# Attention with a dense gated block and a top-two mixture of experts

A Trainium2 kernel in raw Bass, and a series of changes to it. Each change is traced through the code, then its result is given.

The kernel normalises 4096 tokens, adds attention and a dense gated block to `X`, and routes every token to two of 16 experts. Expert rows are scattered to `xslot`, and a loop over 79 slot tiles runs in step on five engines: the sync queue loads `RX`, the tensor engine transposes and multiplies, the scalar and vector engines empty PSUM, and the gpsimd queue scatters the results to `ydram`. PSUM banks are shared by phases: in the loop 0 and 1 hold transposes, 2 and 3 the up products, 4 and 5 the transposed gate products, 6 and 7 the down products. Part of the attention, `attend_rows`, is spread over the loop's steps, and the expert rows are added to `X` near its end and after it. Counting semaphores written by hand order the engines, some accesses only through a chain of several engines.

## The inputs

The reference program's inputs, by name, type and shape:

~~~text
L0_attn_x: float32 [16, 256, 128]
L0_attn_Wq: float32 [8, 8]
L0_attn_Wk: float32 [8, 8]
L0_attn_Wv: float32 [8, 8]
L0_ffn_gate_w: float32 [128, 16]
L0_ffn_gate_b: float32 [16]
L0_ffn_w1: float32 [16, 128, 176]
L0_ffn_b1: float32 [16, 176]
L0_ffn_w3: float32 [16, 128, 176]
L0_ffn_b3: float32 [16, 176]
L0_ffn_w2: float32 [16, 176, 128]
L0_ffn_b2: float32 [16, 128]
L0_ffn_sw1: float32 [128, 352]
L0_ffn_sb1: float32 [352]
L0_ffn_sw3: float32 [128, 352]
L0_ffn_sb3: float32 [352]
L0_ffn_sw2: float32 [352, 128]
L0_ffn_sb2: float32 [128]
~~~

## The kernel

This version passes the check below. Parts that the changes do not touch are left out, as marked.

~~~python
import concourse.bass as bass
from concourse import mybir
from contextlib import ExitStack
ALU = mybir.AluOpType
ACT = mybir.ActivationFunctionType
AX = mybir.AxisListType
F32 = mybir.dt.float32
F32R = mybir.dt.float32r
BF16 = mybir.dt.bfloat16
I32 = mybir.dt.int32
U32 = mybir.dt.uint32
P = 128
C, T = 16, 256
N = C * T
NT = N // P
GT = 4
NG = NT // GT
GW = GT * P
QT = 2 * GT
POOLED = (4, 5)
HT = NT // 2
H, D = 16, 8
NE, F = 16, 176
FH = F // 2
FP = 96
SP3 = 112
F2 = 2 * F
SF = 352
SCH = [(0, 128), (128, 128), (256, 96)]
NB = len(SCH)
NS = (2 * N + NE * (P - 1)) // P
UN = 12
HELD = 4
ROW = P + 16
TOK, CWT = P + 1, P + 2
RS = N // P + 1
ND = NS - 2 * N // P
NSL = NE * RS + ND
NZ = NE + ND
CL, NC = 2, NT // 2
YX = 8
DONE = (HT, HT + 8, HT + 12, HT + 14, NT)
LV = len(DONE) + 1
TAIL = tuple((c, 2) for c in range(0, C - 2, 2)) + ((C - 2, 1), (C - 1, 1))
LOOP_ADDS = (0, 1, 2, 3, 4)
TAIL_PE = 5
TAIL_DVE = (6, 7, 8)
ADD_AT = (58, 59, 61, 62, 64, 65, 67, 68, 70, 71, 73, 74, 76, 77, 79, 80, 81, 81, 82, 82)
COVER = tuple((2 * t * P + NE * (P - 1)) // P for t in DONE)
FETCH = {59: 0, 61: 1, 63: 2, 65: 3, 74: 4, 76: 5}
FINAL = {6: 3, 7: 4, 8: 5}
LOOPED = 60
NW = 11
KEPT = 4
RAW = 8
ATT_AT = tuple(3 + 5 * (n // 2) + 2 * (n % 2) for n in range(16))
ATT_LOOP = 8
WP = P - 1
EARLY = ((2, 3), (5, 6))
EG = 7
G_BANK = (4, 7)
PACE_UP = {0: 4, 1: 5, 4: 6, 14: 8, 18: 9, 20: 10, 23: 11, 25: 12, 27: 13, 42: 16, 43: 17, 48: 18, 49: 19, 54: 20, 56: 21, 58: 22, 59: 23, 62: 24}
PACE_Y = {12: 1, 17: 2, 22: 3, 28: 4, 29: 5, 34: 6, 35: 7, 37: 8}
PACE_W = {21: 1, 24: 2, 26: 3, 31: 4, 40: 5, 44: 6, 50: 7, 53: 8, 57: 9, 60: 10}
PACE_Z = {10: 1, 16: 2, 39: 4, 46: 5, 52: 6}
EPS = 1e-5
BIG = 3.0e38
WQ = NE * F2 // NW
NBIAS = NE * F2
K_ID, K_BLK, K_U, K_ONE = 0, 128, 256, 384
K_REV = 512
K_SLOT = K_REV + NE
K_EOFF = K_SLOT + 1
K_TOK = K_EOFF + NE
K_TOK2 = K_TOK + NT
K_PAD = K_TOK2 + NT
K_FOLD = K_PAD + NZ
K_RND = K_FOLD + P
K_STEP = K_RND + LV * NE
K_GW = K_STEP + LV * NE
K_GB = K_GW + NE
K_SB = K_GB + NE
K_HL = K_SB + 2 * NB
K_FIN = K_HL + NE
K_FINB = K_FIN + UN
KW = K_FINB + UN
WARM = 9
NY = 2 * N + NZ * P
class Chain:
    def __init__(self, eng, sem):
        self.eng, self.sem, self.base, self.n = eng, sem, 0, 0
    def did(self, ins):
        ins.then_inc(self.sem, 1)
        self.n += 1
    def sync(self, ins=None):
        if ins is not None:
            self.did(ins)
        self.eng.wait_ge(self.sem, self.base + self.n)
    def turn(self, start, it, per):
        self.base, self.n = start + it * per, 0
    def after(self, total):
        self.base, self.n = 0, total
def build(nc, d):
    ctx = ExitStack()
    with ctx:
        def sb(name, shape, dt=F32):
            return ctx.enter_context(nc.sbuf_tensor(name, shape, dt))
        def sem(name):
            return ctx.enter_context(nc.semaphore(name))
        xslot = nc.dram_tensor("xslot", (NSL * P, ROW), F32).ap()
        ydram = nc.dram_tensor("ydram", (NY, P), F32).ap()
        vdram = nc.dram_tensor("vdram", (1, C * P), F32).ap()
        bdram = nc.dram_tensor("bdram", (2, NBIAS), F32).ap()
# ... lines 114 to 116 left out
        X = sb("X", [P, NT, P])
        XR = sb("XR", [P, NT, ROW])
# ... lines 119 to 165 left out
        fin = sb("fin", [1, len(FINAL) * UN], I32)
        finf = sb("finf", [1, len(FINAL) * UN])
        sS = sb("sS", [P, 2, NB, GW])
        sG = w13l[:].bitcast(F32)[:, 0:2 * NB * GW].rearrange("p (b c w) -> p b c w", b=2, c=NB)
        vS = sb("vS", [C, P])
        def landing(c, w):
            flat, n = (XR[:].rearrange("p t r -> p (t r)"), c) if c < YX else (xnT, c - YX)
            return flat[:, n * 2 * CL * P:(n + w) * 2 * CL * P].rearrange("p (t k e) -> p t k e", k=2, e=P)
        RX = fw[:, 0:UN * ROW].rearrange("p (u r) -> p u r", r=ROW)
        mixed = fz[:, 0:4 * P].rearrange("p (b w) -> p b w", b=2)
        prod_w = prod[:].rearrange("p b w -> p (b w)")
        sg = prod_w[:, 2 * P:2 * P + 2 * F].rearrange("p (b w) -> p b w", b=2)
        ra = prod_w[:, 2 * P + 2 * F:2 * P + 4 * F].rearrange("p (b w) -> p b w", b=2)
        Wk = fw[:, UN * ROW:UN * ROW + (UN + 4) * P]
        yb = Wk[:, 0:UN * P].rearrange("p (u e) -> p u e", e=P)
        raT = Wk[0:FH + 1, UN * P:(UN + 4) * P].rearrange("p (b w) -> p b w", b=2)
        PS = ctx.enter_context(nc.psum_tensor("PS", [P, 8, 512], F32))
        MX, MX2, R1, R2, SUM, CW1, CW2 = range(7)
        ident = kc[:, K_ID:K_ID + P]
        rev_b = kc[:, K_REV:K_REV + NE].rearrange("p (a e) -> p a e", a=1).to_broadcast([P, HT, NE])
        def over_e(col):
            return col.rearrange("p (t a) -> p t a", a=1).to_broadcast([P, HT, NE])
# ... lines 188 to 190 left out
        k_fz, k_bf, k_wbd, k_mbd, k_bh, k_bl, k_keep, k_warm = (sem(n) for n in ("k_fz", "k_bf", "k_wbd", "k_mbd", "k_bh", "k_bl", "k_keep", "k_warm"))
        d_bst, d_bup, d_fill, d_vs, d_vb = (sem(n) for n in ("d_bst", "d_bup", "d_fill", "d_vs", "d_vb"))
        s_var, s_std, s_rs, s_xn, s_xp, s_tp, s_xt = (sem(n) for n in ("s_var", "s_std", "s_rs", "s_xn", "s_xp", "s_tp", "s_xt"))
        s_gl, s_y, s_pr, s_m2 = (sem(n) for n in ("s_gl", "s_y", "s_pr", "s_m2"))
        s_lg, s_dl, s_ds, s_exg, s_exa, s_v, s_vs = (sem(n) for n in ("s_lg", "s_dl", "s_ds", "s_exg", "s_exa", "s_v", "s_vs"))
        s_cum, s_tot, s_rk, s_em, s_idx, s_cw, s_pad, s_sl, s_slt = (
            sem(n) for n in ("s_cum", "s_tot", "s_rk", "s_em", "s_idx", "s_cw", "s_pad", "s_sl", "s_slt"))
        s_up, s_sg, s_si, s_sm, s_z, s_za = (sem(n) for n in ("s_up", "s_sg", "s_si", "s_sm", "s_z", "s_za"))
        s_at, s_ax = sem("s_at"), sem("s_ax")
        r_am, r_ax = sem("r_am"), sem("r_ax")
        k_s1, k_r1 = (sem(n) for n in ("k_s1", "k_r1"))
        d_sc = [[[sem(f"d_sc{k}{h}{q}") for q in range(2)] for h in range(2)] for k in range(2)]
        d_rx = [sem(f"d_rx{u}") for u in range(UN)]
        d_y = [sem(f"d_y{u}") for u in range(UN)]
        r_tp, r_xh, r_xl, r_up, r_sg, r_a, r_at, r_att, r_dn, r_y = (
            sem(n) for n in ("r_tp", "r_xh", "r_xl", "r_up", "r_sg", "r_a", "r_at", "r_att", "r_dn", "r_y"))
        d_yl = [sem(f"d_yl{i}") for i in range(len(TAIL))]
        d_o = sem("d_o")
        r_f, r_fs = sem("r_f"), sem("r_fs")
# ... lines 210 to 217 left out
        def steps(run, between={}):
            for j in range(-1, NS + 4):
                if j in between:
                    between[j]()
                run(j)
        def has(j):
            return 0 <= j < NS
        block = ctx.enter_context(nc.Block(no_gpsimd_drain=True))
        @block.sync
        def _(sp):
            def load_x(g):
                sp.dma_start(X[:, g * GT:(g + 1) * GT, :].rearrange("p (c b) e -> p c (b e)", b=CL),
                             x_v[:, g * GT // CL:(g + 1) * GT // CL, :]).then_inc(l_x[g], 16)
            for g in range(3):
                load_x(g)
# ... lines 233 to 242 left out
            fz_v = fz.rearrange("p (q r) -> p q r", r=ROW)
            sp.dma_start(xs_v[NE * RS:NSL].rearrange("s p r -> p s r"), fz_v[:, NE:NZ, :]).then_inc(d_fill, 16)
            sp.dma_start(w13, d["w13"]).then_inc(l_w13, 16)
            sp.dma_start(w2, d["w2"]).then_inc(l_w2, 16)
# ... lines 247 to 253 left out
            for e in range(NE):
                sp.reg_load(pad, padr[0:1, e:e + 1])
                row = sp.snap(pad, min_val=e * RS * P, max_val=e * RS * P + N)
                sp.dma_start(xslot[bass.ds(row, P), :], fz_v[:, e, :]).then_inc(d_fill, 16)
            sp.wait_ge(d_vs, 16)
            sp.wait_ge(s_idx, 4)
            sp.wait_ge(s_cw, 4)
            sp.dma_start(Vb.rearrange("p c e -> p (c e)"), vdram.to_broadcast([P, C * P])).then_inc(d_vb, 16)
            sp.wait_ge(d_bst, 32)
            sp.wait_ge(d_fill, 16 + 16 * NE)
            sp.dma_start(w13h[WP:P, :].bitcast(F32), bdram[0:1, :]).then_inc(d_bup, 16)
            sp.wait_ge(s_sm, 2 * NB)
            sp.dma_start(w13l[WP:P, :].bitcast(F32), bdram[1:2, :]).then_inc(d_bup, 16)
            def scattered(h):
                for k in range(2):
                    for q in range(2):
                        sp.wait_ge(d_sc[k][h][q], 16 * QT)
            held = [sp.alloc_register(f"slot{v}") for v in range(HELD)]
            def load(j, u, used):
                at = slice(j, j + 1) if isinstance(j, int) else bass.ds(j, 1)
                sp.reg_load(held[u % HELD], emi[1:2, at])
                if used is not None:
                    sp.wait_ge(d_y[u], 16 * used)
                sl = sp.snap(held[u % HELD], min_val=0, max_val=NSL - 1)
                sp.dma_start(RX[:, u, :], xs_v[bass.ds(sl, 1)].rearrange("s p r -> p (s r)")).then_inc(d_rx[u], 16)
# ... lines 279 to 291 left out
            def fetch(i):
                c, w = TAIL[i]
                sp.dma_start(landing(c, w), y_v[:, c * CL:(c + w) * CL, :, :]).then_inc(d_yl[i], 16)
            with sp.Fori(1, LOOPED // UN) as it:
                for u in range(UN):
                    load(it * UN + u, u, it)
            fetch(FETCH[LOOPED - 1])
            for j in range(LOOPED, NS):
                load(j, j % UN, j // UN)
                if j in FETCH:
                    fetch(FETCH[j])
            def landed(i):
                for j in range(NS - UN, COVER[FINAL[i] - 1]):
                    sp.wait_ge(d_y[j % UN], last[i][j])
            def store_added(i):
                c, w = TAIL[i]
                sp.wait_ge(s_l2, 2 * LOOP_ADDS.index(i) + 2)
                sp.dma_start(out_v[:, c:c + w, :],
                             X[:, c * CL:(c + w) * CL, :].rearrange("p (c b) e -> p c (b e)", b=CL)).then_inc(d_o, 16)
            landed(6)
            fetch(6)
            landed(7)
            fetch(7)
# ... lines 315 to 318 left out
            for i in (7, 8):
                c, w = TAIL[i]
                sp.wait_ge(s_f2, TAIL_DVE.index(i) + 1)
                sp.dma_start(out_v[:, c:c + w, :],
                             X[:, c * CL:(c + w) * CL, :].rearrange("p (c b) e -> p c (b e)", b=CL)).then_inc(d_o, 16)
            for j in range(NS - UN, NS):
                sp.wait_ge(d_y[j % UN], 16 * (j // UN + 1))
            sp.wait_ge(d_o, 16 * len(TAIL))
        @block.gpsimd
        def _(pool):
            ch = Chain(pool, cp)
            def gate():
                pool.sem_inc(p_gate, 1)
            ch.sync(pool.memset(keep, 1.0))
            pool.memset(keep[:, :, 0:1], 0.0).then_inc(k_keep, 1)
            pool.memset(fz, 0.0).then_inc(k_fz, 1)
            pool.memset(XR[:, :, CWT + 1:ROW], 0.0)
            pool.memset(XR[:, :, P:P + 1], 1.0)
# ... lines 337 to 348 left out
            pool.tensor_tensor(wbd[:], wbd[:], kc[:, K_BLK:K_BLK + P].rearrange("p (a b) -> p a b", a=1)
                               .to_broadcast([P, 3, P]), ALU.mult).then_inc(k_wbd, 1)
            for g in POOLED:
                pool.wait_ge(s_rs, g // 2 + 1)
                for t in range(g * GT, (g + 1) * GT):
                    ins = pool.tensor_scalar(XR[:, t, 0:P], X[:, t, :], mv[:, t, 0:1], rstd[:, t:t + 1],
                                             ALU.subtract, ALU.mult)
                ins.then_inc(s_xp, 1)
            ch.sync()
            n = 0
# ... lines 359 to 379 left out
            def run(j):
                if has(j - 3):
                    v = (j - 3) % UN
                    pool.wait_ge(r_y, j - 2)
                    gate()
                    pool.indirect_dma_start(ydram, bass.IndirectOffsetOnAxis(ap=RX[:, v, TOK:TOK + 1].bitcast(I32), axis=0),
                                            yb[:, v, :], None).then_inc(d_y[v], 16)
            steps(run)
        @block.vector
        def _(dve):
            ch = Chain(dve, cd)
            def stats(g):
                dve.wait_ge(l_x[g], 16)
                for t in range(g * GT, (g + 1) * GT):
                    ins = dve.bn_stats(st[:, t, :], X[:, t, :])
                ch.sync(ins)
                for t in range(g * GT, (g + 1) * GT):
                    ins = dve.bn_aggr(mv[:, t, :], st[:, t, :])
                ins.then_inc(s_var, 1)
            def invert(q):
                dve.wait_ge(s_std, q + 1)
                v = rstd[:, q * QT:(q + 1) * QT]
                dve.reciprocal(v, v).then_inc(s_rs, 1)
            def norm(g):
                dve.wait_ge(s_rs, g // 2 + 1)
                for t in range(g * GT, (g + 1) * GT):
                    ins = dve.tensor_scalar(XR[:, t, 0:P], X[:, t, :], mv[:, t, 0:1], rstd[:, t:t + 1],
                                            ALU.subtract, ALU.mult)
                ins.then_inc(s_xn, 1)
            def half(h):
                return slice(h * HT, (h + 1) * HT)
            def flat(v, h):
                return v[:, half(h)].rearrange("p t e -> p (t e)")
# ... lines 413 to 425 left out
            def second(h):
                v = half(h)
                dve.tensor_reduce(sm[:, MX2, v], lg2[:, v], AX.X, ALU.max).then_inc(s_m2, 1)
                dve.wait_ge(s_m2, h + 1)
                ch.sync(dve.tensor_tensor(eq[:, v], lg2[:, v], over_e(sm[:, MX2, v]), ALU.is_equal))
                ch.sync(dve.tensor_tensor(eq[:, v], eq[:, v], rev_b, ALU.mult))
            def third(h):
                v = half(h)
                ch.sync(dve.tensor_reduce(sm[:, R2, v], eq[:, v], AX.X, ALU.max))
                ch.sync(dve.tensor_tensor(m2[:, v], over_e(sm[:, R2, v]), rev_b, ALU.is_equal))
                ch.sync(dve.tensor_tensor(mbf[:, h], m1[:, v].rearrange("p t e -> p e t"),
                                          m2[:, v].rearrange("p t e -> p e t"), ALU.add))
            def weigh(h):
                v = half(h)
                dve.wait_ge(s_exg, 2 * h + 2)
                ch.sync(dve.tensor_reduce(sm[:, SUM, v], ex[:, v], AX.X, ALU.add))
                dve.reciprocal(XR[:, v, CWT:CWT + 1], sm[:, SUM, v].rearrange("p (t a) -> p t a", a=1)).then_inc(s_cw, 1)
                dve.wait_ge(s_cw, 2 * h + 1)
                dve.tensor_tensor(alt[:, v, 1:2], sm[:, CW2, v].rearrange("p (t a) -> p t a", a=1),
                                  XR[:, v, CWT:CWT + 1], ALU.mult).then_inc(s_cw, 1)
            def rank(h):
                dve.wait_ge(k_keep, 1)
                dve.tensor_tensor_scan(cum[:, h].rearrange("p e t -> p (e t)"), keep.rearrange("p e t -> p (e t)"),
                                       mbf[:, h].rearrange("p e t -> p (e t)"), 0.0, ALU.mult, ALU.add).then_inc(s_cum, 1)
            def index(k, h):
                v = half(h)
                m, r = ((m1, R1), (m2, R2))[k]
                dve.wait_ge(s_rk, h + 1)
                if k:
                    dve.wait_ge(s_idx, 2 * h + k)
                ch.sync(dve.tensor_tensor(eq[:, v], PS[:, 4, h * HT * NE:(h + 1) * HT * NE].rearrange("p (e t) -> p t e", e=NE),
                                          m[:, v], ALU.mult))
                dve.tensor_reduce(idx[:, k, v], eq[:, v], AX.X, ALU.max).then_inc(s_idx, 1)
# ... lines 459 to 488 left out
            def slot_table():
# ... lines 490 to 492 left out
                dve.wait_ge(s_tot, 1)
                dve.tensor_tensor(padr[:], PS[0:1, 4, (LV - 1) * NE:LV * NE], kc[0:1, K_EOFF:K_EOFF + NE], ALU.add).then_inc(s_pad, 1)
                ch.sync(dve.tensor_tensor(ntl[:], PS[:, 4, 0:LV * NE], kc[:, K_RND:K_RND + LV * NE], ALU.add))
                ch.sync(dve.tensor_scalar(ntl[:], ntl[:], 7, None, ALU.arith_shift_right))
# ... lines 497 to 508 left out
                ch.sync(dve.tensor_scalar(slf[:, 0:1], slf[:, 0:1], float(NE - 1), None, ALU.min))
                dve.tensor_tensor(slf[:, 1:2], slf[:, 1:2], slot_no, ALU.add).then_inc(s_sl, 1)
            def final_waits():
                reach = se[0:1, 1, :].rearrange("p (k e) -> p k e", e=NE)[:, LV - len(FINAL):LV, NE - 1:NE].to_broadcast([1, len(FINAL), UN])
                at = kc[0:1, K_FIN:K_FIN + UN].rearrange("p (a j) -> p a j", a=1).to_broadcast([1, len(FINAL), UN])
                base = kc[0:1, K_FINB:K_FINB + UN].rearrange("p (a j) -> p a j", a=1).to_broadcast([1, len(FINAL), UN])
                ch.sync(dve.tensor_tensor(finf[:].rearrange("p (k j) -> p k j", j=UN), reach, at, ALU.is_gt))
                dve.scalar_tensor_tensor(out=fin[:].rearrange("p (k j) -> p k j", j=UN),
                                         in0=finf[:].rearrange("p (k j) -> p k j", j=UN), scalar=16.0, in1=base,
                                         op0=ALU.mult, op1=ALU.add).then_inc(s_fin, 1)
            def slots():
                dve.wait_ge(s_slt, 1)
                dve.tensor_copy(emi[:], PS[0:2, 4, LV * NE:LV * NE + NS]).then_inc(s_em, 1)
            def gated(g, b):
                for c, (_, m) in enumerate(SCH):
                    dve.wait_ge(s_si, g * NB + c + 1)
                    dve.tensor_tensor(sS[0:m, b, c, :], sS[0:m, b, c, :], sG[0:m, b, c, :], ALU.mult).then_inc(s_sm, 1)
            def gated_up(g, c):
                m, k, b = SCH[c][1], (c + g) % 2, g % 2
                dve.wait_ge(s_sg, g * NB + c + 2 * NB + 1)
                dve.scalar_tensor_tensor(out=sS[0:m, b, c, :], in0=PS[0:m, 2 + k, :], scalar=sbc[0:m, c, 1:2],
                                         in1=sS[0:m, b, c, :], op0=ALU.add, op1=ALU.mult).then_inc(s_sm, 1)
            def add_z(g):
                dve.wait_ge(s_z, g + 1)
                v = X[:, g * GT:(g + 1) * GT, :].rearrange("p t e -> p (t e)")
                dve.tensor_tensor(v, PS[:, 5 if g < 2 else 4, :], v, ALU.add).then_inc(s_za, 1)
            def mix(out, c):
                prv = pr[:, c, :].rearrange("p (b h) -> p b h", b=2).rearrange(
                    "p b (h a) -> p b h a", a=1).to_broadcast([P, 2, H, D])
                vbv = Vb[:, c:c + 1, :].rearrange("p a (h e) -> p a h e", h=H).to_broadcast([P, 2, H, D])
                return dve.tensor_tensor(out.rearrange("p (b h e) -> p b h e", b=2, h=H), prv, vbv, ALU.mult)
            def attend(g, z_in):
                for k in range(2):
                    c = g * 2 + k
                    ins = mix(PS[:, 7, k * 2 * P:(k + 1) * 2 * P], c)
                ins.then_inc(s_at, 1)
                dve.wait_ge(s_at, g + 1)
                if z_in:
                    dve.wait_ge(s_za, g + 1)
                v = X[:, g * GT:(g + 1) * GT, :].rearrange("p t e -> p (t e)")
                dve.tensor_tensor(v, PS[:, 7, :], v, ALU.add).then_inc(s_ax, 1)
                dve.wait_ge(s_ax, g + 1)
            def score(g):
                dve.wait_ge(s_y, g + 1)
                if g >= 2:
                    ch.sync()
                dve.tensor_tensor(prod[:, g % 2, :].rearrange("p (t e) -> p t e", t=GT),
                                  PS[:, 6 + g % 2, :].rearrange("p (t e) -> p t e", t=GT),
                                  XR[:, g * GT:(g + 1) * GT, 0:P], ALU.mult).then_inc(s_pr, 1)
            def tally(g):
                dve.wait_ge(s_pr, g + 1)
                ch.did(dve.tensor_reduce(sc[:, g * GT * H:(g + 1) * GT * H],
                                         prod[:, g % 2, :].rearrange("p (r d) -> p r d", d=D), AX.X, ALU.add))
            def split(q):
                dve.wait_ge(s_wh, q + 1)
                cols = slice(q * WQ, (q + 1) * WQ)
                dve.tensor_tensor(w13l[0:WP, cols], PS[0:WP, 5, 0:WQ], w13h[0:WP, cols].bitcast(F32), ALU.subtract).then_inc(s_wl, 1)
            def shift_scores():
                ch.sync()
                sc_v = sc[:].rearrange("p (c r) -> p c r", c=C)
                ch.sync(dve.tensor_reduce(mxa[:], sc_v.rearrange("p c r -> p r c"), AX.X, ALU.max))
                dve.tensor_tensor(sd[:], sc_v, mxa[:].rearrange("p (a r) -> p a r", a=1).to_broadcast([P, C, 2 * H]),
                                  ALU.subtract).then_inc(s_ds, 1)
            def shares():
                dve.wait_ge(s_exa, 1)
                ch.sync(dve.tensor_reduce(mxa[:], pr[:].rearrange("p c r -> p r c"), AX.X, ALU.add))
                ch.sync(dve.reciprocal(mxa[:], mxa[:]))
                ch.sync(dve.tensor_tensor(pr[:], pr[:],
                                          mxa[:].rearrange("p (a r) -> p a r", a=1).to_broadcast([P, C, 2 * H]), ALU.mult))
                dve.wait_ge(d_vb, 16)
            gated(0, 0)
            first(1)
            add_z(0)
            second(1)
            gated(1, 1)
            weigh(1)
            gated_up(2, 0)
# ... lines 586 to 630 left out
            attend(0, True)
            gated_up(5, 2)
            attend(1, True)
            split(6)
            gated_up(6, 0)
            attend(2, True)
            attend(3, True)
            split(7)
            gated_up(6, 1)
            gated_up(6, 2)
            split(8)
            add_z(5)
            gated_up(7, 0)
            gated_up(7, 1)
            split(9)
            dve.wait_ge(s_w, RAW)
            dve.memset(Wk[64:96, UN * P:(UN + 4) * P], 1.0).then_inc(k_r1, 1)
            gated_up(7, 2)
            split(10)
            def run(j):
                if has(j + 1):
                    b = (j + 1) % 2
                    dve.wait_ge(r_xh, j + 2)
                    dve.tensor_tensor(rxl[:, b, :], PS[:, b, 0:P], rxh[:, b, :].bitcast(F32), ALU.subtract).then_inc(r_xl, 1)
                if has(j):
                    b = j % 2
                    dve.wait_ge(r_sg, j + 1)
                    dve.tensor_tensor(ra[:, b, :], sg[:, b, :], PS[:, 2 + b, F:F2], ALU.mult).then_inc(r_a, 1)
                if has(j - 2):
                    b, v = j % 2, (j - 2) % UN
                    dve.wait_ge(r_dn, j - 1)
                    dve.tensor_scalar(yb[:, v, :], PS[:, 6 + b, 0:P], RX[:, v, CWT:CWT + 1], None, ALU.mult).then_inc(r_y, 1)
            def attend_rows(n):
                c, b, k = ATT_LOOP + n // 2, n // 2 % 2, n % 2
                if n == 0:
                    dve.wait_ge(d_fill, 16 + 16 * NE)
                if k == 0:
                    mix(mixed[:, b, :], c).then_inc(r_am, 1)
                else:
                    dve.wait_ge(r_am, n // 2 + 1)
                    dve.wait_ge(s_za, c // 2 + 1)
                    o = X[:, c * CL:(c + 1) * CL, :].rearrange("p t e -> p (t e)")
                    dve.tensor_tensor(o, mixed[:, b, :], o, ALU.add).then_inc(r_ax, 1)
            def add_rows(n):
                i, b, k = LOOP_ADDS[n // 4], n // 2 % 2, n % 2
                c, w = TAIL[i]
                o = X[:, (c + b) * CL:(c + b + 1) * CL, :]
                rows = landing(c, w)[:, b * CL:(b + 1) * CL, k, :]
                if k:
                    dve.wait_ge(s_l1, n // 2 + 1)
                else:
                    dve.wait_ge(d_yl[i], 16)
                    if n == 0:
                        dve.wait_ge(r_ax, len(ATT_AT) // 2)
                dve.tensor_tensor(o, rows, o, ALU.add).then_inc(s_l2 if k else s_l1, 1)
            for j in range(-1, NS + 4):
                if j == 0:
                    add_z(6)
                if j == 1:
                    add_z(7)
                run(j)
                for n, at in enumerate(ATT_AT):
                    if at == j:
                        attend_rows(n)
                for n, at in enumerate(ADD_AT):
                    if at == j:
                        add_rows(n)
            for n, i in enumerate(TAIL_DVE):
                c, w = TAIL[i]
                o = X[:, c * CL:(c + w) * CL, :]
                dve.wait_ge(d_yl[i], 16)
                dve.tensor_tensor(o, landing(c, w)[:, :, 0, :], o, ALU.add).then_inc(s_f1, 1)
                dve.wait_ge(s_f1, n + 1)
                dve.tensor_tensor(o, o, landing(c, w)[:, :, 1, :], ALU.add).then_inc(s_f2, 1)
        @block.scalar
        def _(act):
            def early(n):
                g, c = n // NB, n % NB
                m = SCH[c][1]
                act.wait_ge(s_up, n + 1)
                act.activation(sS[0:m, g, c, :], PS[0:m, EARLY[n % 2][0], :], ACT.Identity, bias=sbc[0:m, c, 0:1]).then_inc(s_sg, 1)
                act.activation(sG[0:m, g, c, :], PS[0:m, EARLY[n % 2][1], :], ACT.Identity, bias=sbc[0:m, c, 1:2]).then_inc(s_sg, 1)
            def silus(g):
                for c, (_, m) in enumerate(SCH):
                    act.wait_ge(s_sg, 2 * (g * NB + c) + 2)
                    act.activation(sS[0:m, g, c, :], sS[0:m, g, c, :], ACT.Silu).then_inc(s_si, 1)
            def shifted_exp(h):
                act.wait_ge(s_dl, h + 1)
                v = slice(h * HT, (h + 1) * HT)
                act.activation(ex[:, v, :].rearrange("p t e -> p (t e)"), lg[:, v, :].rearrange("p t e -> p (t e)"), ACT.Exp).then_inc(s_exg, 1)
            def deviation(q):
                act.wait_ge(s_var, 2 * q + 2)
                act.activation(rstd[:, q * QT:(q + 1) * QT], mv[:, q * QT:(q + 1) * QT, 1], ACT.Sqrt,
                               bias=eps[:, 0:1]).then_inc(s_std, 1)
            def copies(g):
                act.wait_ge(s_tp, g + 1)
                for k in range(2):
                    act.activation(xnT[:, g * GW + k * T:g * GW + (k + 1) * T], PS[:, g % 2, k * T:(k + 1) * T],
                                   ACT.Copy, accum_out=xsum[:, 2 * g + k:2 * g + k + 1]).then_inc(s_xt, 1)
            def second_exp(h):
                act.wait_ge(s_m2, h + 1)
                act.activation(sm[:, CW2, h * HT:(h + 1) * HT], sm[:, MX2, h * HT:(h + 1) * HT], ACT.Exp).then_inc(s_exg, 1)
            def gates(g, c):
                m, b = SCH[c][1], g % 2
                k = (c + g) % 2
                act.wait_ge(s_up, g * NB + c + 1)
                act.activation(sS[0:m, b, c, :], PS[0:m, k, :], ACT.Silu, bias=sbc[0:m, c, 0:1]).then_inc(s_sg, 1)
            def high(q):
                act.wait_ge(s_w, q + 1)
                act.activation(w13h[0:WP, q * WQ:(q + 1) * WQ], PS[0:WP, 5, 0:WQ], ACT.Copy).then_inc(s_wh, 1)
            act.wait_ge(k_warm, 1)
            act.activation(eps[:, 1:2], eps[:, 0:1], ACT.Sqrt)
# ... lines 743 to 760 left out
            act.wait_ge(l_b, 16)
            act.activation(bhi[:], braw[:], ACT.Copy).then_inc(k_bh, 1)
            silus(0)
            copies(6)
            copies(7)
            early(5)
            act.wait_ge(k_mbd, 1)
            act.activation(mbd[:], PS[:, 0, 0:P], ACT.Copy).then_inc(k_mbd, 1)
            act.wait_ge(s_v, 1)
            act.activation(vS[:], PS[0:C, 1, 0:P], ACT.Copy).then_inc(s_vs, 1)
            silus(1)
            shifted_exp(1)
# ... lines 773 to 811 left out
            def run(j):
                if has(j + 1):
                    b = (j + 1) % 2
                    act.wait_ge(r_tp, j + 2)
                    act.activation(rxh[:, b, :], PS[:, b, 0:P], ACT.Copy).then_inc(r_xh, 1)
                if has(j):
                    b = j % 2
                    act.wait_ge(r_up, j + 1)
                    act.activation(sg[:, b, :], PS[:, 2 + b, 0:F], ACT.Silu).then_inc(r_sg, 1)
                if has(j - 1):
                    b = (j - 1) % 2
                    act.wait_ge(r_at, j)
                    act.activation(raT[0:FH, b, :], PS[0:FH, 5 - b, 0:2 * P], ACT.Copy).then_inc(r_att, 1)
            act.wait_ge(k_r1, 1)
            steps(run)
            c, w = TAIL[TAIL_PE]
            act.wait_ge(r_f, 1)
            act.activation(X[:, c * CL:(c + w) * CL, :].rearrange("p t e -> p (t e)"), PS[:, 0, :], ACT.Copy).then_inc(r_fs, 1)
            act.wait_ge(r_fs, 1)
            act.dma_start(out_v[:, c:c + w, :],
                          X[:, c * CL:(c + w) * CL, :].rearrange("p (c b) e -> p c (b e)", b=CL)).then_inc(d_o, 16)
            c, w = TAIL[TAIL_DVE[0]]
            act.wait_ge(s_f2, 1)
            act.dma_start(out_v[:, c:c + w, :],
                          X[:, c * CL:(c + w) * CL, :].rearrange("p (c b) e -> p c (b e)", b=CL)).then_inc(d_o, 16)
        @block.tensor
        def _(pe):
            def turn(g):
                if g in POOLED:
                    pe.wait_ge(s_xp, POOLED.index(g) + 1)
                else:
                    pe.wait_ge(s_xn, g + 1 - sum(o < g for o in POOLED))
                if g >= 2:
                    pe.wait_ge(s_xt, 2 * g - 2)
                for t in range(GT):
                    ins = pe.transpose(PS[:, g % 2, t * P:(t + 1) * P], XR[:, g * GT + t, 0:P], ident)
                ins.then_inc(s_tp, 1)
            def bias(h):
                pe.matmul(PS[:, G_BANK[h], 0:HT * NE].rearrange("p (t e) -> p t e", e=NE), kc[0:1, K_ONE:K_ONE + P],
                          gb.rearrange("p (a e) -> p a e", a=1).to_broadcast([1, HT, NE]), start=True, stop=False)
            def logits(g):
                pe.wait_ge(s_xt, 2 * g + 2)
                for t in range(g * GT, (g + 1) * GT):
                    k = t % HT
                    ins = pe.matmul(PS[:, G_BANK[t // HT], k * NE:(k + 1) * NE], xnT[:, t * P:(t + 1) * P], gw, start=False, stop=(k == HT - 1))
                ins.then_inc(s_gl, 1)
            def rank(h):
                at = PS[:, 4, h * HT * NE:(h + 1) * HT * NE].rearrange("p (e t) -> p e t", e=NE)
                pe.wait_ge(k_bf, 1)
                pe.wait_ge(s_cum, h + 1)
                pe.matmul(at, lbf[:], mbf[:, h], start=True, stop=False)
                pe.matmul(at, obf[0:2, :], eob[:].rearrange("p (e a) -> p e a", a=1).to_broadcast([2, NE, HT]), start=False, stop=False)
                if h:
                    pe.matmul(at, obf[:], cum[:, 0, :, HT - 1:HT].to_broadcast([P, NE, HT]), start=False, stop=False)
                pe.matmul(at, obf[:], cum[:, h], start=False, stop=True).then_inc(s_rk, 1)
            def project(g):
                if g >= 2:
                    pe.wait_ge(s_pr, g - 1)
                for t in range(GT):
                    tile = g * GT + t
                    ins = pe.matmul(PS[:, 6 + g % 2, t * P:(t + 1) * P], xnT[:, tile * P:(tile + 1) * P], mbd[:],
                                    start=True, stop=True)
                ins.then_inc(s_y, 1)
            def up(g, c):
                f, m = SCH[c]
                k = (c + g) % 2
                if g == 2 and c < 2:
                    pe.wait_ge(s_sg, 4 * NB - 2)
                else:
                    pe.wait_ge(s_sm, g * NB + c - 1)
                xv = xnT[:, g * GW:(g + 1) * GW]
                pe.matmul(PS[0:m, k, :], sw1[:, f:f + m], xv, start=True, stop=True)
                pe.matmul(PS[0:m, 2 + k, :], sw3[:, f:f + m], xv, start=True, stop=True).then_inc(s_up, 1)
            def fold(q):
                if q:
                    pe.wait_ge(s_wl, q)
                else:
                    pe.wait_ge(l_w13, 16)
                    pe.wait_ge(s_za, 2)
                pe.matmul(PS[:, 5, 0:WQ], kc[:, K_FOLD:K_FOLD + P], w13[:, q * WQ:(q + 1) * WQ],
                          start=True, stop=True).then_inc(s_w, 1)
            def early(n):
                f, m = SCH[n % NB]
                if n >= 2:
                    pe.wait_ge(s_sg, 2 * n - 2)
                xv = xnT[:, (n // NB) * GW:(n // NB + 1) * GW]
                pe.matmul(PS[0:m, EARLY[n % 2][0], :], sw1[:, f:f + m], xv, start=True, stop=True)
                pe.matmul(PS[0:m, EARLY[n % 2][1], :], sw3[:, f:f + m], xv, start=True, stop=True).then_inc(s_up, 1)
            def down(g):
                b = g % 2
# ... lines 902 to 904 left out
                elif g:
                    pe.wait_ge(s_za, g)
                for t in range(GT):
                    zt = PS[:, 5 if g < 2 else 4, t * P:(t + 1) * P]
                    for c, (_, m) in enumerate(SCH):
                        k = m + (c == NB - 1)
                        ins = pe.matmul(zt, sS[0:k, b, c, t * P:(t + 1) * P], sw2[0:k, c, :], start=(c == 0), stop=(c == NB - 1))
                ins.then_inc(s_z, 1)
            pe.wait_ge(k_warm, 2)
            for _ in range(WARM):
# ... lines 915 to 944 left out
            pe.matmul(PS[:, 0, 0:P], wbd[:, 0, :], wbd[:, 1, :], start=True, stop=True).then_inc(k_mbd, 1)
            pe.matmul(PS[0:C, 1, 0:P], xsum[:], wbd[:, 2, :], start=True, stop=True).then_inc(s_v, 1)
            pe.wait_ge(s_sg, 4 * NB)
            pe.wait_ge(k_s1, 1)
# ... lines 949 to 963 left out
            for k in range(LV):
                at = PS[:, 4, k * NE:(k + 1) * NE]
                ins = pe.matmul(at, obf[:], cum[:, 0, :, HT - 1], start=True, stop=(k < 2))
                if k >= 2:
                    ins = pe.matmul(at, obf[:], cum[:, 1, :, DONE[k - 1] - HT - 1], start=False, stop=True)
            ins.then_inc(s_tot, 1)
            project(2)
            up(3, 1)
# ... lines 972 to 976 left out
            pe.wait_ge(s_sl, 1)
            pe.matmul(PS[0:2, 4, LV * NE:LV * NE + NS], slf[:], ident[0:NS, 0:NS], start=True, stop=True).then_inc(s_slt, 1)
            project(4)
            up(4, 1)
# ... lines 981 to 1004 left out
            fold(10)
            pe.wait_ge(s_sm, NG * NB - 1)
            held = [pe.alloc_register(f"expert{v}") for v in range(HELD)]
            def read_expert(j, u):
                at = slice(j, j + 1) if isinstance(j, int) else bass.ds(j, 1)
                pe.reg_load(held[u % HELD], emi[0:1, at])
            def expert(u):
                return pe.snap(held[u % HELD], min_val=0, max_val=NE - 1)
            def run(j):
                if has(j + 1):
                    b, v = (j + 1) % 2, (j + 1) % UN
                    if j == 0:
                        pe.wait_ge(s_sm, NG * NB)
                    pe.wait_ge(d_rx[v], 16 * ((j + 1) // UN + 1))
                    pe.transpose(PS[:, b, 0:P], RX[:, v, 1:P + 1], ident).then_inc(r_tp, 1)
                if has(j):
                    b = j % 2
                    e = expert(j)
                    if j == 0:
                        pe.wait_ge(s_wl, NW)
                        pe.wait_ge(d_bup, 32)
                        pe.wait_ge(l_w2, 16)
                    pe.wait_ge(r_xl, j + 1)
                    for k, (x, w) in enumerate(((rxh, w13h), (rxl, w13h), (rxh, w13l))):
                        ins = pe.matmul(PS[:, 2 + b, 0:F2], x[:, b, :], w[:, bass.ds(e * F2, F2)], start=(k == 0), stop=(k == 2))
                    ins.then_inc(r_up, 1)
                    if has(j + 1):
                        read_expert(j + 1, j + 1)
                if has(j - 1):
                    b = (j - 1) % 2
                    pe.wait_ge(r_a, j)
                    if j == 2:
                        pe.wait_ge(s_za, NG)
                    pe.transpose(PS[0:FH, 5 - b, 0:P], ra[:, b, 0:FH], ident)
                    pe.transpose(PS[0:FH, 5 - b, P:2 * P], ra[:, b, FH:F], ident).then_inc(r_at, 1)
                if has(j - 2):
                    b = j % 2
                    e = expert(j - 2)
                    if j == 2:
                        pe.wait_ge(s_ax, ATT_LOOP // 2)
                    pe.wait_ge(r_att, j - 1)
                    if not has(j - 1):
                        pe.wait_ge(r_y, j - 3)
                    for k in range(2):
                        n = FH + 1 - k
                        ins = pe.matmul(PS[:, 6 + b, 0:P], raT[0:n, b, k * P:(k + 1) * P],
                                        w2[0:n, bass.ds(e * 2 * P + k * P, P)], start=(k == 0), stop=(k == 1))
                    ins.then_inc(r_dn, 1)
            read_expert(0, 0)
            steps(run, {0: lambda: down(6), 1: lambda: down(7)})
            pe.wait_ge(r_xl, NS)
            c, w = TAIL[TAIL_PE]
            pe.wait_ge(d_yl[TAIL_PE], 16)
            pe.wait_ge(r_ax, len(ATT_AT) // 2)
            at = PS[:, 0, :].rearrange("p (t e) -> p t e", e=P)
            pe.matmul(at, ident, X[:, c * CL:(c + w) * CL, :], start=True, stop=False)
            pe.matmul(at, ident, landing(c, w)[:, :, 0, :], start=False, stop=False)
            pe.matmul(at, ident, landing(c, w)[:, :, 1, :], start=False, stop=True).then_inc(r_f, 1)
def constants():
    import numpy as np
    k = np.zeros((P, KW), np.float32)
    i, j = np.arange(P)[:, None], np.arange(P)[None, :]
    k[:, K_ID:K_ID + P] = i == j
# ... lines 1068 to 1088 left out
def arrays_of(inp):
# ... lines 1090 to 1107 left out
    r = {
        "x": a["L0_attn_x"].reshape(N, P),
        "kc": kc,
        "wqk": np.concatenate([np.tile(a["L0_attn_Wq"], (H, H)), np.tile(a["L0_attn_Wk"], (H, H)),
                               np.tile(a["L0_attn_Wv"].T, (H, H))], axis=1),
# ... lines 1113 to 1118 left out
def program(nc, arrays):
    d = {n: nc.dram_tensor(f"in_{n}", v.shape, mybir.dt.from_np(v.dtype), kind="ExternalInput").ap()
         for n, v in arrays.items()}
    d["out"] = nc.dram_tensor("out_0", (N, P), F32, kind="ExternalOutput").ap()
    build(nc, d)
def kernel(**inputs):
    import concourse.bacc as bacc
    from concourse.bass_utils import run_bass_kernel_spmd
    arrays = arrays_of(inputs)
    nc = bacc.Bacc("TRN2", target_bir_lowering=False, num_devices=1)
    program(nc, arrays)
    r = run_bass_kernel_spmd(nc, [{f"in_{n}": v for n, v in arrays.items()}], core_ids=[0])
    return r.results[0]["out_0"].reshape(C, T, P)
~~~

## The check

Each version is built for the chip and then run in the instruction-level simulator with its race detector on. The run must end, and the outputs must be finite and agree with the reference within bounds. A version can fail by a data race (a PSUM bank conflict among them), a semaphore race, a deadlock, NaN or inf, wrong values, a read of memory that it has not written, or a refusal by the build. The simulator fills memory that was never written with NaN and refuses most reads of bytes that still belong to an earlier tile.

## Change 1, to the kernel above

~~~diff
--- before.py
+++ after.py
@@ -172,7 +172,6 @@
             flat, n = (XR[:].rearrange("p t r -> p (t r)"), c) if c < YX else (xnT, c - YX)
             return flat[:, n * 2 * CL * P:(n + w) * 2 * CL * P].rearrange("p (t k e) -> p t k e", k=2, e=P)
         RX = fw[:, 0:UN * ROW].rearrange("p (u r) -> p u r", r=ROW)
-        mixed = fz[:, 0:4 * P].rearrange("p (b w) -> p b w", b=2)
         prod_w = prod[:].rearrange("p b w -> p (b w)")
         sg = prod_w[:, 2 * P:2 * P + 2 * F].rearrange("p (b w) -> p b w", b=2)
         ra = prod_w[:, 2 * P + 2 * F:2 * P + 4 * F].rearrange("p (b w) -> p b w", b=2)
@@ -197,7 +196,7 @@
             sem(n) for n in ("s_cum", "s_tot", "s_rk", "s_em", "s_idx", "s_cw", "s_pad", "s_sl", "s_slt"))
         s_up, s_sg, s_si, s_sm, s_z, s_za = (sem(n) for n in ("s_up", "s_sg", "s_si", "s_sm", "s_z", "s_za"))
         s_at, s_ax = sem("s_at"), sem("s_ax")
-        r_am, r_ax = sem("r_am"), sem("r_ax")
+        r_sh, r_am, r_ax = sem("r_sh"), sem("r_am"), sem("r_ax")
         k_s1, k_r1 = (sem(n) for n in ("k_s1", "k_r1"))
         d_sc = [[[sem(f"d_sc{k}{h}{q}") for q in range(2)] for h in range(2)] for k in range(2)]
         d_rx = [sem(f"d_rx{u}") for u in range(UN)]
@@ -532,15 +531,15 @@
                 dve.wait_ge(s_z, g + 1)
                 v = X[:, g * GT:(g + 1) * GT, :].rearrange("p t e -> p (t e)")
                 dve.tensor_tensor(v, PS[:, 5 if g < 2 else 4, :], v, ALU.add).then_inc(s_za, 1)
-            def mix(out, c):
-                prv = pr[:, c, :].rearrange("p (b h) -> p b h", b=2).rearrange(
+            def mix(out, share, c):
+                prv = share.rearrange("p (b h) -> p b h", b=2).rearrange(
                     "p b (h a) -> p b h a", a=1).to_broadcast([P, 2, H, D])
                 vbv = Vb[:, c:c + 1, :].rearrange("p a (h e) -> p a h e", h=H).to_broadcast([P, 2, H, D])
                 return dve.tensor_tensor(out.rearrange("p (b h e) -> p b h e", b=2, h=H), prv, vbv, ALU.mult)
             def attend(g, z_in):
                 for k in range(2):
                     c = g * 2 + k
-                    ins = mix(PS[:, 7, k * 2 * P:(k + 1) * 2 * P], c)
+                    ins = mix(PS[:, 7, k * 2 * P:(k + 1) * 2 * P], pr[:, c, :], c)
                 ins.then_inc(s_at, 1)
                 dve.wait_ge(s_at, g + 1)
                 if z_in:
@@ -662,15 +661,16 @@
                     dve.tensor_scalar(yb[:, v, :], PS[:, 6 + b, 0:P], RX[:, v, CWT:CWT + 1], None, ALU.mult).then_inc(r_y, 1)
             def attend_rows(n):
                 c, b, k = ATT_LOOP + n // 2, n // 2 % 2, n % 2
+                mixed = PS[:, 6 + b, P:3 * P]
                 if n == 0:
-                    dve.wait_ge(d_fill, 16 + 16 * NE)
+                    dve.wait_ge(r_sh, 1)
                 if k == 0:
-                    mix(mixed[:, b, :], c).then_inc(r_am, 1)
+                    mix(mixed, PS[:, 0, P + n * H:P + n * H + 2 * H], c).then_inc(r_am, 1)
                 else:
                     dve.wait_ge(r_am, n // 2 + 1)
                     dve.wait_ge(s_za, c // 2 + 1)
                     o = X[:, c * CL:(c + 1) * CL, :].rearrange("p t e -> p (t e)")
-                    dve.tensor_tensor(o, mixed[:, b, :], o, ALU.add).then_inc(r_ax, 1)
+                    dve.tensor_tensor(o, mixed, o, ALU.add).then_inc(r_ax, 1)
             def add_rows(n):
                 i, b, k = LOOP_ADDS[n // 4], n // 2 % 2, n % 2
                 c, w = TAIL[i]
@@ -686,6 +686,7 @@
             for j in range(-1, NS + 4):
                 if j == 0:
                     add_z(6)
+                    dve.tensor_copy(PS[:, 0, P:3 * P], pr[:, ATT_LOOP:C, :].rearrange("p c r -> p (c r)")).then_inc(r_sh, 1)
                 if j == 1:
                     add_z(7)
                 run(j)
~~~

The change moves `attend_rows`' `mixed` buffer from `fz` into columns `P:3P` of PSUM banks 6 and 7, and its shares from `pr` into bank 0, replacing the `d_fill` wait with `r_sh`. Two things are to be checked: whether the loop's `start=True` matmuls into banks 6 and 7 leave `mixed` intact and ordered, and whether bank 0's `P:3P` is free from the copy until the last `mix`.

The down matmuls write `PS[:, 6 + b, 0:P]`, and `mixed` lies in columns 128 to 383. `start=True` clears accumulation bits and not data, so the bytes of `mixed` survive. Order is missing, though: the first `mix` writes bank 6 after the vector engine's `run(3)`, and the tensor engine's step 4 writes bank 6 after waiting for `r_xl` 5 and `r_a` 4, both raised inside that `run(3)`.

Bank 0 breaks sooner. The copy into `PS[:, 0, P:3*P]` follows `add_z(6)`, and its only mark is `r_sh`, which the vector engine alone waits for. The tensor engine's `run(1)` begins by transposing tile 2 into `PS[:, 0, 0:P]`. Before that it has waited for `r_xl` 1, from the vector engine's `run(-1)`, and in `down(7)` for `s_za` 7, from `add_z(6)`. Both precede the copy; `r_xl` 2 and `r_a` 1, which follow it, are awaited after the transpose.

Disjoint columns do not help: the Trainium skill's page "PSUM — Partial Sum Buffer" puts collisions at bank and quadrant. Two unordered writers meet in bank 0.

Verdict: it fails with a data race.

Result: the version failed with a data race.

~~~text
PsumBankConflict: PSUM bank conflict (core 0): PE WRITE(PS) and the earlier DVE WRITE(PS) both use PSUM bank 0, partitions 0-31, and nothing orders them: the earlier instruction is DVE instruction #233 and engine PE is only synchronized with DVE instructions through #232. Two engines may not access one 2048-byte PSUM bank within the same 32-partition quadrant at the same time, reads included and whether or not their bytes overlap (here partitions 0-127 on DVE and 0-127 on PE): the bank is one single-ported RAM per partition and the hardware does not arbitrate. On trn2 the NEFF runs to completion and NRT reports TRAINIUM_NC_ERROR_TYPE_PSUM_COLLISION (NRT_EXEC_COMPLETED_WITH_ERR, code 1004), a colliding read can return corrupted data and a colliding Activation or DVE write is mostly dropped; measured for every pairing of a PE write, an Activation read or write and a DVE read or write in one block, clean across quadrants and across banks. Order the two with a semaphore wait, or put them on different banks. (neuron-cc's scheduler fences such pairs, in a pass concourse does not run; Tile serializes the accesses to each PSUM bank.)
[cut]
~~~

## Change 2, to the kernel above

~~~diff
--- before.py
+++ after.py
@@ -637,10 +637,12 @@
             attend(3, True)
             split(7)
             gated_up(6, 1)
+            attend(4, True)
             gated_up(6, 2)
             split(8)
             add_z(5)
             gated_up(7, 0)
+            attend(5, True)
             gated_up(7, 1)
             split(9)
             dve.wait_ge(s_w, RAW)
~~~

The change inserts `attend(4, True)` and `attend(5, True)` among the vector engine's steps before the expert loop, leaving `ATT_LOOP`, `ATT_AT` and `attend_rows` as they are. Two things are to be checked: whether `attend` and `attend_rows` together add each chunk's attention to `X` exactly once, and whether the tensor engine's wait on `s_ax` still covers the last use of PSUM bank 7 by `attend`.

`attend(4, True)` forms the product of `pr` and `Vb` for chunks 8 and 9 and adds it to `X` tiles 16 to 19; `attend(5, True)` does the same for chunks 10 and 11, tiles 20 to 23. Neither call alters `pr` or `Vb`. In the loop, `attend_rows` takes `c = ATT_LOOP + n // 2` with `ATT_LOOP` 8 and n from 0 to 15, which is chunks 8 to 15. For each it mixes the same `pr` and `Vb` and adds the product to the same rows. Chunks 0 to 7 and 12 to 15 therefore receive their attention once, and chunks 8 to 11 receive it twice.

`pe.wait_ge(s_ax, ATT_LOOP // 2)` still asks for 4 although `s_ax` now reaches 6. Bank 7 is covered by another line: `attend(5, True)` ends by waiting for `s_ax` 6, `split(10)` follows it on the vector engine, and the tensor engine waits for `s_wl` 11 at step 0, before its first bank 7 write at step 3.

Ordering holds, so both additions land. Four of the sixteen chunks leave with one attention term too many.

Verdict: it gives wrong values.

Result: the version gave wrong values.

~~~text
output 0 (16, 256, 128): relative error 6.883e-02 (under 2e-2 is asked for); farthest at (10, 183, 107): 24.56618881225586 for 12.567160606384277
~~~

## Change 3, to the kernel above

~~~diff
--- before.py
+++ after.py
@@ -172,7 +172,6 @@
             flat, n = (XR[:].rearrange("p t r -> p (t r)"), c) if c < YX else (xnT, c - YX)
             return flat[:, n * 2 * CL * P:(n + w) * 2 * CL * P].rearrange("p (t k e) -> p t k e", k=2, e=P)
         RX = fw[:, 0:UN * ROW].rearrange("p (u r) -> p u r", r=ROW)
-        mixed = fz[:, 0:4 * P].rearrange("p (b w) -> p b w", b=2)
         prod_w = prod[:].rearrange("p b w -> p (b w)")
         sg = prod_w[:, 2 * P:2 * P + 2 * F].rearrange("p (b w) -> p b w", b=2)
         ra = prod_w[:, 2 * P + 2 * F:2 * P + 4 * F].rearrange("p (b w) -> p b w", b=2)
@@ -197,7 +196,7 @@
             sem(n) for n in ("s_cum", "s_tot", "s_rk", "s_em", "s_idx", "s_cw", "s_pad", "s_sl", "s_slt"))
         s_up, s_sg, s_si, s_sm, s_z, s_za = (sem(n) for n in ("s_up", "s_sg", "s_si", "s_sm", "s_z", "s_za"))
         s_at, s_ax = sem("s_at"), sem("s_ax")
-        r_am, r_ax = sem("r_am"), sem("r_ax")
+        r_sh, r_am, r_ax = sem("r_sh"), sem("r_am"), sem("r_ax")
         k_s1, k_r1 = (sem(n) for n in ("k_s1", "k_r1"))
         d_sc = [[[sem(f"d_sc{k}{h}{q}") for q in range(2)] for h in range(2)] for k in range(2)]
         d_rx = [sem(f"d_rx{u}") for u in range(UN)]
@@ -532,15 +531,15 @@
                 dve.wait_ge(s_z, g + 1)
                 v = X[:, g * GT:(g + 1) * GT, :].rearrange("p t e -> p (t e)")
                 dve.tensor_tensor(v, PS[:, 5 if g < 2 else 4, :], v, ALU.add).then_inc(s_za, 1)
-            def mix(out, c):
-                prv = pr[:, c, :].rearrange("p (b h) -> p b h", b=2).rearrange(
+            def mix(out, share, c):
+                prv = share.rearrange("p (b h) -> p b h", b=2).rearrange(
                     "p b (h a) -> p b h a", a=1).to_broadcast([P, 2, H, D])
                 vbv = Vb[:, c:c + 1, :].rearrange("p a (h e) -> p a h e", h=H).to_broadcast([P, 2, H, D])
                 return dve.tensor_tensor(out.rearrange("p (b h e) -> p b h e", b=2, h=H), prv, vbv, ALU.mult)
             def attend(g, z_in):
                 for k in range(2):
                     c = g * 2 + k
-                    ins = mix(PS[:, 7, k * 2 * P:(k + 1) * 2 * P], c)
+                    ins = mix(PS[:, 7, k * 2 * P:(k + 1) * 2 * P], pr[:, c, :], c)
                 ins.then_inc(s_at, 1)
                 dve.wait_ge(s_at, g + 1)
                 if z_in:
@@ -661,16 +660,17 @@
                     dve.wait_ge(r_dn, j - 1)
                     dve.tensor_scalar(yb[:, v, :], PS[:, 6 + b, 0:P], RX[:, v, CWT:CWT + 1], None, ALU.mult).then_inc(r_y, 1)
             def attend_rows(n):
-                c, b, k = ATT_LOOP + n // 2, n // 2 % 2, n % 2
+                c, k = ATT_LOOP + n // 2, n % 2
+                mixed = PS[:, 4, 2 * P:4 * P]
                 if n == 0:
-                    dve.wait_ge(d_fill, 16 + 16 * NE)
+                    dve.wait_ge(r_sh, 1)
                 if k == 0:
-                    mix(mixed[:, b, :], c).then_inc(r_am, 1)
+                    mix(mixed, PS[:, 4, n * H:n * H + 2 * H], c).then_inc(r_am, 1)
                 else:
                     dve.wait_ge(r_am, n // 2 + 1)
                     dve.wait_ge(s_za, c // 2 + 1)
                     o = X[:, c * CL:(c + 1) * CL, :].rearrange("p t e -> p (t e)")
-                    dve.tensor_tensor(o, mixed[:, b, :], o, ALU.add).then_inc(r_ax, 1)
+                    dve.tensor_tensor(o, mixed, o, ALU.add).then_inc(r_ax, 1)
             def add_rows(n):
                 i, b, k = LOOP_ADDS[n // 4], n // 2 % 2, n % 2
                 c, w = TAIL[i]
@@ -688,6 +688,9 @@
                     add_z(6)
                 if j == 1:
                     add_z(7)
+                if j == 2:
+                    dve.wait_ge(s_za, NG)
+                    dve.tensor_copy(PS[:, 4, 0:2 * P], pr[:, ATT_LOOP:C, :].rearrange("p c r -> p (c r)")).then_inc(r_sh, 1)
                 run(j)
                 for n, at in enumerate(ATT_AT):
                     if at == j:
@@ -821,7 +824,7 @@
                 if has(j - 1):
                     b = (j - 1) % 2
                     act.wait_ge(r_at, j)
-                    act.activation(raT[0:FH, b, :], PS[0:FH, 5 - b, 0:2 * P], ACT.Copy).then_inc(r_att, 1)
+                    act.activation(raT[0:FH, b, :], PS[0:FH, 5, 0:2 * P], ACT.Copy).then_inc(r_att, 1)
             act.wait_ge(k_r1, 1)
             steps(run)
             c, w = TAIL[TAIL_PE]
@@ -1042,8 +1045,8 @@
                     e = expert(j - 2)
                     if j == 2:
                         pe.wait_ge(s_ax, ATT_LOOP // 2)
-                    pe.wait_ge(r_att, j - 1)
                     if not has(j - 1):
+                        pe.wait_ge(r_att, j - 1)
                         pe.wait_ge(r_y, j - 3)
                     for k in range(2):
                         n = FH + 1 - k
~~~

The change puts the loop's attention shares and `mixed` in PSUM bank 4, makes the scalar engine copy `raT` from bank 5, and limits one `r_att` wait to the last step. Two things are to be checked: whether the `ra` transposes write the bank that copy reads and leave bank 4 alone, and whether each matmul reading `raT` is ordered after the copy that fills it.

The transposes still write `PS[0:FH, 5 - b, ...]` with `b = (j - 1) % 2`, so odd tiles go to bank 4, while the scalar engine's copy now reads bank 5 for every tile. At step 2, tile 1 goes to bank 4. Before that transpose the tensor engine waits for `r_xl` 3 and `r_a` 2, both raised in the vector engine's `run(1)`, and for `s_za` 8, raised by `add_z(7)` ahead of it. The copy of the shares into `PS[:, 4, 0:2*P]` comes after `run(1)`. Its only mark is `r_sh`, and the vector engine alone waits for that. The copy and the transpose both write bank 4 in partitions 0 to 87 with nothing between them. Odd tiles would also get `raT` from the wrong bank.

The `r_att` wait now stands under `if not has(j - 1)`, true only at step 80 of the down matmuls. At step 2 they read tile 0's `raT`, which the scalar engine fills in `run(1)` after raising `r_xh` 3 and `r_sg` 2, the last of its marks that reach the tensor engine by then. That is a second fault. It is met later, because step 2 issues the bank 4 transposes before its down matmuls.

Verdict: it fails with a data race.

Result: the version failed with a data race.

~~~text
PsumBankConflict: PSUM bank conflict (core 0): PE WRITE(PS) and the earlier DVE WRITE(PS) both use PSUM bank 4, partitions 0-31, and nothing orders them: the earlier instruction is DVE instruction #238 and engine PE is only synchronized with DVE instructions through #237. Two engines may not access one 2048-byte PSUM bank within the same 32-partition quadrant at the same time, reads included and whether or not their bytes overlap (here partitions 0-127 on DVE and 0-87 on PE): the bank is one single-ported RAM per partition and the hardware does not arbitrate. On trn2 the NEFF runs to completion and NRT reports TRAINIUM_NC_ERROR_TYPE_PSUM_COLLISION (NRT_EXEC_COMPLETED_WITH_ERR, code 1004), a colliding read can return corrupted data and a colliding Activation or DVE write is mostly dropped; measured for every pairing of a PE write, an Activation read or write and a DVE read or write in one block, clean across quadrants and across banks. Order the two with a semaphore wait, or put them on different banks. (neuron-cc's scheduler fences such pairs, in a pass concourse does not run; Tile serializes the accesses to each PSUM bank.)
[cut]
~~~
